# A change to a kernel

A Trainium2 kernel in Tile. Each change is traced through the code before it is run; then its result is given, and at the end why.

## The inputs

From the reference program:

~~~python
kernel_name = 'mk_xattn_ffn_d1_seqx_r4_3b9cda'
~~~

The reference program's inputs, by name, type and shape:

~~~text
x: float32 [8, 256, 512]
ctx_2048: float32 [8, 256, 512]
mask_Bx1x2048_fk1: float32 [8, 1, 512]
L0_xattn_Wq: float32 [256, 256]
L0_xattn_bq: float32 [256]
L0_xattn_Wk: float32 [256, 256]
L0_xattn_bk: float32 [256]
L0_xattn_Wv: float32 [256, 256]
L0_xattn_bv: float32 [256]
L0_ffn_router_w: float32 [8, 512]
L0_ffn_shared_gate: float32 [352, 512]
L0_ffn_shared_up: float32 [352, 512]
L0_ffn_shared_down: float32 [512, 352]
L0_ffn_w_gate: float32 [8, 352, 512]
L0_ffn_w_up: float32 [8, 352, 512]
L0_ffn_w_down: float32 [8, 512, 352]
~~~

## The kernel

This version passes the check below. Parts that the changes do not touch are left out, as marked.

~~~python
from collections import deque
from contextlib import ExitStack
import concourse.bass as bass
import concourse.tile as tile
from concourse import mybir
from concourse.masks import make_identity, make_upper_triangular
from concourse._compat import with_exitstack
F32 = mybir.dt.float32
BF16 = mybir.dt.bfloat16
I32 = mybir.dt.int32
AF = mybir.ActivationFunctionType
ALU = mybir.AluOpType
AX = mybir.AxisListType
PSUM = bass.MemoryType.PSUM
P = 128
B, C, T = 8, 256, 512
HEADS, HD = 16, 16
E, I = 8, 352
NKC = T // P
ICH = [(0, 128), (128, 128), (256, 96)]
ECH = [(0, 128), (128, 128), (I - 128, 128)]
BIG = 1.0e6
EPS = 1e-5
NG = 4
NSTEP = 4
NB = B - 1
ROWS = 2 * NB * P
NT = 2 * 2 * NB + E - 1
# ... lines 29 to 46 left out
    w_up: bass.AP,
    w_down: bass.AP,
    out: bass.AP,
):
    nc = tc.nc
    ctx.enter_context(tc.manual_schedule())
    def pool(name, bufs, **kw):
        return ctx.enter_context(tc.tile_pool(name=name, bufs=bufs, **kw))
    const = pool("const", 1)
    wts = pool("wts", 1)
    one = pool("one", 1)
# ... lines 58 to 68 stand in the diff
        if turn[0]:
            nc.vector.tensor_copy(dst, ps)
        else:
            nc.scalar.copy(dst, ps)
    S = {}
    def load_batch(b, queues=None):
        q1, q2 = queues or (nc.sync, nc.sync)
        xt = two.tile([P, 2, T], F32, tag="x", name=f"x{b}")
        q1.dma_start(out=xt, in_=x[b].rearrange("(h p) t -> p h t", p=P))
        mb = one.tile([P, T], F32, tag="mb", name=f"mb{b}")
        q2.dma_start(out=mb, in_=mask[b, 0].partition_broadcast(P))
        ct = one.tile([P, 2, T], F32, tag="ctx", name=f"ctx{b}")
# ... lines 81 to 87 stand in the diff
    load_batch(0, (nc.sync, nc.scalar))
    wk_nat, wv_nat = load_square(Wk), load_square(Wv)
    ident = const.tile([P, P], F32, name="ident")
# ... lines 91 to 97 stand in the diff
        for a in range(2):
            row = NG * side + 2 * a
            nc.scalar.dma_start(out=bnat[row : row + 2, :, a, :], in_=by_group[a])
    alpha = const.tile([P, 2, 2, NG // 2], F32, name="alpha")
    beta = const.tile([P, 2, 2], F32, name="beta")
    mine = const.tile([P, 2], F32, name="mine")
    pt = ps_m.tile([P, 2, 2, NG // 2], F32, tag="mm", name="pt")
    nc.tensor.transpose(
        pt.rearrange("p s a c -> p (s a c)"), bnat.rearrange("r j a d -> r (j a d)"), ident[: 2 * NG, : 2 * NG]
    )
    nc.vector.tensor_scalar(alpha[:, 0], pt[:, 0], 0.25, None, ALU.mult)
    nc.vector.tensor_copy(alpha[:, 1], pt[:, 1])
    for a in range(2):
        r = HD * (1 - a)
        R0, R1, R2 = (rowis[:, r + i : r + i + 1] for i in range(3))
        nc.vector.tensor_reduce(mine[:, a : a + 1], rowis[:, HD * a : HD * a + HD], AX.X, ALU.add)
        nc.vector.tensor_scalar(beta[:, 0, a : a + 1], R0, -BIG, None, ALU.mult)
        nc.vector.tensor_add(beta[:, 1, a : a + 1], R0, R1)
        for R, big in ((R1, -BIG), (R0, BIG)):
            nc.vector.scalar_tensor_tensor(
                alpha[:, 0, a], R.to_broadcast([P, 2]), big, alpha[:, 0, a], ALU.mult, ALU.add
# ... lines 119 to 128 left out
    before = const.tile([P, P], BF16, name="before")
    make_upper_triangular(nc, before, 1.0, diag=False)
# ... lines 131 to 133 left out
    upto = const.tile([P, E, E], F32, name="upto")
    nc.gpsimd.memset(upto, 0.0)
    for e in range(E):
        nc.gpsimd.memset(base0[:, e : e + 1], float(ROWS * e))
        nc.gpsimd.memset(upto[:, e, : e + 1], 1.0)
    tv = const.tile([P, NT], F32, name="tv")
    nc.gpsimd.iota(tv, [[1, NT]], channel_multiplier=0, allow_small_or_imprecise_dtypes=True)
    HIT = const.tile([P, NB, 2, 2, E], F32, name="HIT")
    POS = const.tile([P, NB, 2, 2], F32, name="POS")
    WT = const.tile([P, NB, 2, 2], F32, name="WT")
    HZ = []
    for i in range(2):
        HZ.append(const.tile([P, I], BF16, name=f"hz{i}"))
    bvb = const.tile([P, C], F32, name="bvb")
    NM = []
    for i in range(2):
        nm = const.tile([P, NSTEP, P], F32, name=f"nm{i}")
        nc.gpsimd.memset(nm, 0.0)
        NM.append(nm)
    xs = dram.tile([E * ROWS, T], BF16, name="xs")
    gu16 = dram.tile([E, 2, I, T], BF16, name="gu16")
    d16 = dram.tile([E, T, I], BF16, name="d16")
    ys = dram.tile([NT * P, T], F32, name="ys")
    ACC = [[dram.tile([P, T], F32, name=f"accd{b}_{tt}") for tt in range(2)] for b in range(NB)]
    WqT = wts.tile([P, 2, 2, 4, 2, HD], F32, name="WqT")
    WkT = wts.tile([P, 2, 2, 4, 2, HD], F32, name="WkT")
    WvT = wts.tile([P, 2, C], F32, name="WvT")
    def turn_square(nat):
        pt = ps_m.tile([P, 2, 2, P], F32, tag="mm", name="pt")
        for kc in range(2):
            for oh in range(2):
                nc.tensor.transpose(pt[:, kc, oh, :], nat[:, oh, kc * P : (kc + 1) * P], ident)
        return pt.rearrange("p k o c -> p k (o c)")
    guT = wts.tile([P, E, 2, NKC, I], BF16, name="guT")
    dT = wts.tile([P, E, 3, T], BF16, name="dT")
# ... lines 169 to 175 stand in the diff
            nc.tensor.transpose(pt[:, kc, :], nat[:, kc * P : (kc + 1) * P], ident[:E, :E])
        nc.vector.tensor_copy(sguT[:, 1, :, I:], pt)
# ... lines 178 to 184 stand in the diff
                for kc in range(NKC):
                    nc.tensor.transpose(pt[:, kc, :n], nat[:n, kc * P : (kc + 1) * P], ident[:n, :n])
# ... lines 187 to 193 stand in the diff
                for ic, (i0, n) in enumerate(ICH):
                    nc.tensor.transpose(pt[:n, ic, :], nat[:, i0 : i0 + n], ident)
                cols = slice(hc * P, (hc + 1) * P)
                evacuate(dst[:, 0:2, cols], pt[:, 0:2, :])
                evacuate(dst[: ICH[2][1], 2, cols], pt[: ICH[2][1], 2, :])
            return go
        def of(gate, up, down, gu, d):
            for m, W in ((0, gate), (1, up)):
                for ic in range(3):
                    yield lambda W=W, m=m, ic=ic: up_rows(W, gu[:, m], ic)
            for hc in range(NKC):
                yield lambda hc=hc: down_rows(down, d, hc)
        todo = list(of(shared_gate, shared_up, shared_down, sguT, sdT))
        ahead = deque()
        def one_more():
            while todo and len(ahead) < 3:
                ahead.append(todo.pop(0)())
            ahead.popleft()()
        return [(0.5, one_more)] * len(todo)
    def expert_weights():
# ... lines 214 to 217 left out
        def turned(e, i):
            if i < 2:
                nc.sync.dma_start_transpose(out=guT[:, e, i], in_=gu16[e, i])
            else:
                nc.sync.dma_start_transpose(out=dT[:, e, 0:2], in_=d16[e, :, : 2 * P])
                nc.sync.dma_start_transpose(out=dT[:, e, 2], in_=d16[e, :, I - P :])
                nc.gpsimd.memset(dT[: 3 * P - I, e, 2], 0.0)
        return [[lambda e=e, i=i, f=f: f(e, i) for e in range(E) for i in range(3)] for f in (cast, turned)]
    def norm_stats(row):
        mv = four.tile([P, 2], F32, tag="mv", name="mv")
        st = two.tile([P, 6], F32, tag="st", name="st")
        nc.vector.bn_stats(st, row)
        nc.vector.bn_aggr(mv, st)
        ve = two.tile([P, 1], F32, tag="ve", name="ve")
        nc.vector.tensor_scalar(ve, mv[:, 1:2], EPS, None, ALU.add)
        rs = four.tile([P, 1], F32, tag="rs", name="rs")
        nc.gpsimd.tensor_tensor(rs, ve, mhalf, ALU.pow)
        return mv, rs
    def mask_context(b):
        s = S[b]
        for i in range(2):
            nc.gpsimd.tensor_mul(s["ctx"][:, i, :], s["ctx"][:, i, :], s["mb"])
    def start_stats(b, i):
        s = S[b]
        s["stats", i] = norm_stats(s["x"][:, i, :])
    def start_norm(b, engine):
        s = S[b]
# ... lines 245 to 251 stand in the diff
        if only in (None, 0):
            V = two.tile([P, 4, HEADS // 2, 3, HD], F32, tag="V", name=f"V{b}")
            nc.gpsimd.memset(V[:, :, :, 1, :].rearrange("p s h d -> p (s h) d"), 1.0)
            S[b]["V"] = V
        V = S[b]["V"]
        ct = S[b]["ctx"]
        by_pair = lambda t: t.rearrange("p (h o d) -> p o h d", o=2, d=HD)
        for sc in range(4) if only is None else [only]:
            ps = ps_m.tile([P, C], F32, tag="mm", name="psv")
            for kc in range(2):
                nc.tensor.matmul(
                    ps, ct[:, kc, sc * P : (sc + 1) * P], WvT[:, kc, :], start=(kc == 0), stop=(kc == 1)
                )
            for odd in range(2):
                nc.vector.scalar_tensor_tensor(
                    V[:, sc, :, 2 * odd, :],
                    by_pair(bvb)[:, odd], mcol[:, b * 4 + sc : b * 4 + sc + 1], by_pair(ps)[:, odd],
                    ALU.mult, ALU.add,
                )
    QK = {}
    EXTRA = {}
    def extra_rows(G, side, engine):
        b, g = divmod(G, NG)
        if True:
            for a in range(2):
                t = three.tile([P, T], F32, tag="extra", name=f"extra{side}_{G + a}")
                engine.tensor_scalar(
                    t, S[b]["mb"], alpha[:, side, a, g // 2 : g // 2 + 1], beta[:, side, a : a + 1],
                    ALU.mult, ALU.add,
                )
                EXTRA[G + a, side] = t
    def project_qk(G, side):
        b, g = divmod(G, NG)
        W, rhs = ((WqT, S[b]["xm"]), (WkT, S[b]["ctx"]))[side]
        ps = ps_m.tile([P, T], F32, tag="mm", name="psk" if side else "psq")
        for kc in range(2):
            nc.tensor.matmul(
                ps, W[:, kc, g // 2].rearrange("p j a d -> p (j a d)"), rhs[:, kc, :],
                start=(kc == 0), stop=(kc == 1),
            )
        for a in range(2):
            t = four.tile([P, T], F32, tag="qk"[side], name=f"{'qk'[side]}{G + a}")
            nc.vector.scalar_tensor_tensor(
                t, ps, mine[:, a : a + 1], EXTRA.pop((G + a, side)), ALU.mult, ALU.add
            )
            QK.setdefault(G + a, []).append(t)
    def row_max(G, tci, half, tag="s1"):
        q, k = QK[G]
        ps = ps_s.tile([P, 2, T], F32, tag=tag, name=tag)
        for jj in range(2):
            r = slice(32 * (2 * half + jj), 32 * (2 * half + jj) + 32)
            nc.tensor.matmul(ps[:, jj, :], q[r, tci * P : (tci + 1) * P], k[r, :], start=True, stop=True)
        c0 = 64 * half + HD * (1 - G % 2) + 2
        nc.vector.reduce_max(NM[G % 2][:, tci, c0 : c0 + 33 : 32], ps, axis=AX.X)
    def take_max(G):
        q, _ = QK[G]
        ps = ps_m.tile([P, T], F32, tag="mm", name="psn")
        for tci in range(NSTEP):
# ... lines 310 to 312 left out
    def exp_scores(G, sc, half):
        q, k = QK[G]
        if (G, sc) not in ET:
            ET[G, sc] = {}
        ps = ps_s.tile([P, 2, T], F32, tag="s2", name="s2")
        for jj in range(2):
            r = slice(32 * (2 * half + jj), 32 * (2 * half + jj) + 32)
            nc.tensor.matmul(ps[:, jj, :], k[r, sc * P : (sc + 1) * P], q[r, :], start=True, stop=True)
        e = three.tile([P, 2, T], F32, tag="e", name="e")
        nc.scalar.activation(e, ps, AF.Exp)
        ET[G, sc][half] = e
    AVT = {}
    def attend(G, sc):
        b, g = divmod(G, NG)
        V = S[b]["V"]
        if sc == 0:
            AVT[G] = ps_av.tile([P, T], F32, tag="av", name="av")
        et = ET.pop((G, sc))
        for j in (2, 3, 0, 1):
            nc.tensor.matmul(
                AVT[G][32 * j : 32 * j + 32, :],
                V[:, sc, 2 * g + j // 2, j % 2 : j % 2 + 2, :].rearrange("p o d -> p (o d)"),
                et[j // 2][:, j % 2, :],
                start=(sc == 0),
                stop=(sc == NSTEP - 1),
            )
    UT = {}
    def divide_copy(G):
        u = one.tile([P, T], F32, tag="u", name=f"u{G}")
        nc.scalar.copy(u, AVT.pop(G))
        UT[G] = u
    OT = {}
    def divide(G):
        b, g = divmod(G, NG)
        u = UT.pop(G)
        ps = ps_m.tile([P, NSTEP, P], F32, tag="mm", name="psd")
        for tci in range(NSTEP):
            nc.tensor.transpose(ps[:, tci, :], u[:, tci * P : (tci + 1) * P], ident)
        if g % 2 == 0:
            OT[b, g // 2] = one.tile([P, NSTEP, 2, 4, HD], F32, tag="O", name=f"O{G}")
        blocks = ps.rearrange("p c (h k d) -> p (c h) k d", k=4, d=HD)
        rd = two.tile([P, 2 * NSTEP, 2, 1], F32, tag="rd16", name="rd")
        nc.vector.reciprocal(rd[:, :, :, 0], blocks[:, :, 1:3, 0])
        m = mcol[:, 4 * b : 4 * b + 4].rearrange("p (c o) -> p c o", o=1)
        by_c = rd.rearrange("p (c h) o x -> p c (h o x)", h=2)
        nc.vector.tensor_mul(by_c, by_c, m.to_broadcast([P, NSTEP, 4]))
        for o in range(2):
            nc.vector.tensor_mul(
                OT[b, g // 2][:, :, g % 2, o::2, :],
                ps.rearrange("p c (h k d) -> p c h k d", k=4, d=HD)[:, :, :, 3 * o, :],
                rd.rearrange("p (c h) o x -> p c h o x", h=2)[:, :, :, o, :].to_broadcast([P, NSTEP, 2, HD]),
            )
    def residual(b, tt):
        s = S[b]
        ps = ps_m.tile([P, T], F32, tag="mm", name="psx")
# ... lines 368 to 374 stand in the diff
        S[b]["tstats", tt] = norm_stats(S[b]["acc", tt])
    def token_norm(b, tt):
        s = S[b]
# ... lines 378 to 384 stand in the diff
    def late(tag):
        if tag not in LATE:
            LATE[tag] = one.tile([P, 4, T], BF16, tag=tag, name="late_" + tag)
        return LATE[tag]
    def turn_tokens(b, tt):
# ... lines 390 to 396 stand in the diff
        for kc in range(NKC):
            nc.tensor.transpose(ps[:, kc, :], xn[:, kc * P : (kc + 1) * P], ident)
        cols = slice(tt * P, (tt + 1) * P)
        nc.scalar.copy(s["xT"][:, :, cols], ps)
        if b >= NB:
            nc.gpsimd.tensor_copy(s["xTb"][:, :, cols], s["xT"][:, :, cols])
        else:
            s["xnb", tt] = two.tile([P, T], BF16, tag="xnb", name="xnb")
            nc.gpsimd.tensor_copy(s["xnb", tt], xn)
    def route(b):
        sm = lambda nm, n=E: one.tile([P, 2, n], F32, tag="r_" + nm, name=nm)
# ... lines 408 to 410 left out
        def logits():
            ps = ps_m.tile([P, 2, E], F32, tag="mm", name="psr")
            for tt in range(2):
                nc.tensor.transpose(ps[:, tt, :], S[b]["logT"][:, tt * P : (tt + 1) * P], ident[:E, :E])
# ... lines 415 to 421 left out
        def weights():
# ... lines 423 to 426 left out
        def pick(i):
            left = t["w"] if i == 0 else t["left"]
            best = sm("best", 1)
            t[i] = hit = HIT[:, b, i] if b < NB else sm(f"hit{i}")
# ... lines 431 to 433 left out
        def first(i):
            first, hit = sm("first", 1), t[i]
            nc.vector.reduce_max(first[:, :, 0], hit, axis=AX.X)
            nc.vector.tensor_tensor(hit, hit, wide(first), ALU.is_equal)
            if i == 0:
                t["left"] = sm("left")
                nc.vector.scalar_tensor_tensor(t["left"], hit, -2.0, t["w"], ALU.mult, ALU.add)
        def combine():
            nc.vector.tensor_add(t[0], t[0], t[1])
            comb16 = one.tile([P, 2, E], BF16, tag="r_comb16", name="comb16")
            nc.vector.tensor_mul(comb16, t["w"], t[0])
            comb = sm("comb")
            nc.vector.tensor_scalar(comb, comb16, 0.5, None, ALU.mult)
            S[b]["comb"] = comb
        def of_choice(x):
            return x.rearrange("p (o t) e -> p o t e", o=1).to_broadcast([P, 2, 2, E])
        def share():
            w16 = one.tile([P, 2, E], BF16, tag="r_comb16", name="comb16")
            nc.vector.tensor_copy(w16, t["w"])
            part = one.tile([P, 2, 2, E], F32, tag="r_part", name="part")
            nc.vector.scalar_tensor_tensor(part, HIT[:, b], 0.5, of_choice(w16), ALU.mult, ALU.mult)
            nc.vector.reduce_sum(WT[:, b], part, axis=AX.X)
            t["h16"] = h16 = one.tile([P, 2, E], BF16, tag="r_h16", name="h16")
            nc.vector.tensor_add(h16, t[0], t[1])
        def count():
            h16 = t["h16"]
            ps = ps_m.tile([P, 3, E], F32, tag="mm", name="psc")
            nc.tensor.matmul(ps[:, 0], before, h16[:, 0], start=True, stop=True)
            nc.tensor.matmul(ps[:, 1], before, h16[:, 1], start=True, stop=False)
# ... lines 463 to 467 left out
            nc.vector.tensor_tensor(
                row, ps[:, 0:2], start.rearrange("p (o e) -> p o e", o=1).to_broadcast([P, 2, E]), ALU.add
            )
            NEXT[0] = two.tile([P, E], F32, tag="r_next", name="next")
            nc.vector.tensor_add(NEXT[0], start, ps[:, 2])
        def place():
            part = one.tile([P, 2, 2, E], F32, tag="r_part", name="part")
            nc.vector.tensor_mul(part, HIT[:, b], of_choice(t["row"]))
            nc.vector.reduce_sum(POS[:, b], part, axis=AX.X)
            at = two.tile([P, 2, 2], I32, tag="r_at", name="at")
            nc.vector.tensor_copy(at, POS[:, b])
            for tt in range(2):
                for i in range(2):
                    nc.gpsimd.indirect_dma_start(
                        xs[:, :], bass.IndirectOffsetOnAxis(ap=at[:, i, tt : tt + 1], axis=0),
                        S[b]["xnb", tt][:, :], None,
                    )
        return [
            (0.15, logits), (0.0, shift), (0.0, weights), (0.0, lambda: pick(0)), (0.0, lambda: first(0)),
            (0.0, lambda: pick(1)), (0.0, lambda: first(1)),
        ] + ([(0.0, share), (0.4, count), (0.0, place)] if b < NB else [(0.0, combine)])
    NEXT = [base0]
    M = {}
    def expert_map():
        sm = lambda nm, n: one.tile([P] + n, F32, tag="m_" + nm, name=nm)
# ... lines 493 to 495 left out
        def tiles():
            n = t["n"] = sm("n", [E])
            nc.vector.tensor_sub(n, NEXT[0], base0)
            full = sm("wide", [E, 2 * NB])
            thr = row8(tv[:, : 2 * NB]).to_broadcast([P, E, 2 * NB])
            nc.vector.tensor_scalar(n, n, 1.0 / P, None, ALU.mult)
            nc.vector.tensor_tensor(full, col(n).to_broadcast([P, E, 2 * NB]), thr, ALU.is_gt)
            nc.vector.reduce_sum(n, full, axis=AX.X)
        def ends():
            part = sm("part", [E, E])
            nc.vector.tensor_mul(part, upto, row8(t["n"]).to_broadcast([P, E, E]))
            t["end"] = end = sm("end", [E])
            nc.vector.reduce_sum(end, part, axis=AX.X)
            t["shift"] = shift = sm("shift", [E])
            nc.vector.tensor_sub(shift, end, t["n"])
            nc.vector.scalar_tensor_tensor(shift, shift, float(P), base0, ALU.mult, ALU.subtract)
        def experts():
            t["past"] = past = sm("wide", [NT, E - 1])
            nc.vector.tensor_tensor(
                past, row8(t["end"][:, : E - 1]).to_broadcast([P, NT, E - 1]),
# ... lines 516 to 519 left out
            M["e"] = ei = one.tile([P, NT], I32, tag="m_ei", name="ei")
            nc.vector.tensor_copy(ei, e)
        def rows():
# ... lines 523 to 528 left out
            nc.vector.scalar_tensor_tensor(r, tv, float(P), r, ALU.mult, ALU.subtract)
            M["row"] = ri = one.tile([P, NT], I32, tag="m_ri", name="ri")
            nc.vector.tensor_scalar(ri, r, float((E * ROWS) - P), None, ALU.min)
        def back():
            flat = "p b i t -> p (b i t)"
            part = sm("wide", [4 * NB, E])
            nc.vector.tensor_mul(
                part, HIT.rearrange("p b i t e -> p (b i t) e"), row8(t["shift"]).to_broadcast([P, 4 * NB, E])
            )
            y = sm("y", [4 * NB])
            nc.vector.reduce_sum(y, part, axis=AX.X)
            M["y"] = yi = one.tile([P, NB, 2, 2], I32, tag="m_yi", name="yi")
            nc.vector.tensor_add(yi.rearrange(flat), y, POS.rearrange(flat))
        return [(0.0, f) for f in (tiles, ends, experts, rows, back)]
    def expert_tiles():
# ... lines 544 to 546 left out
        def registers(what, t, engine, most):
            if t % PIECE == 0:
                n = min(PIECE, NT - t)
                _, rs = nc.values_load_multi_w_load_instructions(
                    M[what][0:1, t : t + n], engines=(engine,), min_val=0, max_val=most
                )
                M[what, engine] = {**M.get((what, engine), {}), **{t + i: r for i, r in enumerate(rs)}}
            return M[what, engine][t]
        def fetch(t):
            if t < NT:
                row = registers("row", t, mybir.EngineType.SP, E * ROWS - P)
                XT[t] = late("ctx")[:, t % 4, :].rearrange("p (k n) -> p k n", n=P)
                nc.sync.dma_start_transpose(out=XT[t], in_=xs[bass.ds(row, P), :])
# ... lines 560 to 567 stand in the diff
                        ps, xT[:, kc, :], guT[:, bass.ds(e, 1), m, kc, :].rearrange("p o i -> p (o i)"),
                        start=(kc == 0), stop=(kc == NKC - 1),
                    )
            th = two.tile([P, I], F32, tag="th", name="eth")
            nc.scalar.activation(th, pg, AF.Tanh, scale=0.5)
# ... lines 573 to 579 stand in the diff
            evacuate(HT[t], ps)
# ... lines 581 to 593 stand in the diff
        for t in range(NT + 2):
            if t == 0:
                todo.append((0.0, lambda: [fetch(i) for i in range(AHEAD)]))
            if t < NT:
                todo.append((1.3, lambda t=t: gate_up_of(t)))
            if 2 <= t:
                todo.append((0.7, lambda t=t: down_of(t - 2)))
            if 1 <= t <= NT:
                todo.append((0.2, lambda t=t: turn_h(t - 1)))
# ... lines 603 to 609 stand in the diff
            for g, i in ((both[:, 0, :], 0), (both[:, 1, :], 1)):
                nc.gpsimd.indirect_dma_start(
                    g, None, ys[:, :], bass.IndirectOffsetOnAxis(ap=M["y"][:, b, i, tt : tt + 1], axis=0)
                )
        def add(b, tt):
            a, *gs = S[b].pop(("back", tt))
            for i, g in enumerate(gs):
                nc.vector.scalar_tensor_tensor(a, g, WT[:, b, i, tt : tt + 1], a, ALU.mult, ALU.add)
            nc.sync.dma_start(out=out[b, tt * P : (tt + 1) * P, :], in_=a)
        tiles = [(b, tt) for b in range(NB) for tt in range(2)]
        todo = [lambda: fetch(*tiles[0])]
        for this, nxt in zip(tiles, tiles[1:] + [None]):
            def go(this=this, nxt=nxt):
                if nxt:
                    fetch(*nxt)
# ... lines 625 to 631 stand in the diff
        def product(ps, m, ic, more=0):
# ... lines 633 to 644 stand in the diff
            t["th"] = th
        def first():
            nc.vector.scalar_tensor_tensor(hs[e][:, 0:2, :], t["th"], 1.0, t[1], ALU.add, ALU.mult)
# ... lines 648 to 655 stand in the diff
            nc.vector.scalar_tensor_tensor(hs[e][:n, 2, :], th[:n, :], 1.0, t["gu"][:n, 1, :], ALU.add, ALU.mult)
# ... lines 657 to 739 stand in the diff
    for nat, dst, scale in ((wq_nat, WqT, 0.25), (wk_nat, WkT, 1.0)):
        pt = turn_square(nat)
        for kc in range(2):
            for a in range(2):
                by_row = pt[:, kc, :].rearrange("p (c a j d) -> p c a j d", c=2, a=2, j=4)[:, :, a]
                at = dst[:, kc, :, :, a, :]
                if scale == 1.0:
                    nc.scalar.copy(at, by_row)
                else:
                    nc.scalar.mul(at, by_row, scale)
# ... lines 750 to 756 stand in the diff
    nc.tensor.transpose(pt, mnat, ident[: B * 4, : B * 4])
    nc.vector.tensor_copy(mcol, pt)
    nc.sync.dma_start(out=bvb, in_=bv.partition_broadcast(P))
    project_qk(0, 0)
    extra_rows(0, 1, nc.vector)
    project_qk(0, 1)
    for r in range(8 + LEAD):
        row_max(r // 8, r % 8 // 2, r % 2, ("s1", "s2")[r % 2])
        if r % 2 == 1 and r < 8:
            project_v(0, r // 2)
        if r == 7:
            take_max(0)
        if r == 0:
# ... lines 770 to 775 stand in the diff
    nc.gpsimd.memset(blank, 0.0)
    def clear(e):
        nc.sync.dma_start(
# ... lines 779 to 803 stand in the diff
                st, half = divmod(h, 2)
                R = 8 * (G + 1) + h + LEAD
# ... lines 806 to 830 stand in the diff
                    mask_context(b + 1)
                if g == 1 and h in (2, 3) and b + 1 < B:
# ... lines 833 to 844 stand in the diff
    def some(n):
        for _ in range(min(n, len(behind))):
            behind.popleft()()
    attend(last - 1, NSTEP - 1)
    divide_copy(last - 1)
    some(3)
    divide(last - 1)
    some(3)
    residual(B - 1, 1)
    token_stats(B - 1, 1)
    some(3)
    token_norm(B - 1, 1)
# ... lines 857 to 863 stand in the diff
    for _, go in back:
        go()
_INS = [
    "x", "ctx_2048", "mask_Bx1x2048_fk1",
    "L0_xattn_Wq", "L0_xattn_bq", "L0_xattn_Wk", "L0_xattn_bk", "L0_xattn_Wv", "L0_xattn_bv",
    "L0_ffn_router_w", "L0_ffn_shared_gate", "L0_ffn_shared_up", "L0_ffn_shared_down",
    "L0_ffn_w_gate", "L0_ffn_w_up", "L0_ffn_w_down",
]
_OUTS = [((B, C, T), "float32")]
def kernel(**inputs):
# ... lines 874 to 880 left out
    for name in _INS:
        a = _np.ascontiguousarray(inputs[name])
        arrays[f"in_{name}_dram"] = a
        args.append(nc.dram_tensor(f"in_{name}_dram", a.shape, _mybir.dt.from_np(a.dtype), kind="ExternalInput").ap())
    for i, (shape, dtype) in enumerate(_OUTS):
        dt = _mybir.dt.from_np(_np.dtype(dtype))
        args.append(nc.dram_tensor(f"out_{i}_dram", shape, dt, kind="ExternalOutput").ap())
# ... lines 888 to 892 left out
~~~

## The check

Each version is built for the chip and then run in the instruction-level simulator with its race detector on. The run must end, and the outputs must be finite and agree with the reference within bounds. A version can fail by a data race, a semaphore race, a deadlock, NaN or inf, wrong values, a read of memory that it has not written, or a refusal by the build. The simulator fills memory that was never written with NaN and refuses most reads of bytes that still belong to an earlier tile. Tile gives a tile its slot at its first write; tiles of one tag take their slots in the order in which the code first writes them, while other ready work may be reordered; a deadlock over slots is found when the kernel is built.

## Change 1, to the kernel above

~~~diff
--- before.py
+++ after.py
@@ -58,11 +58,17 @@
     two = pool("two", 2)
     three = pool("three", 3)
     four = pool("four", 4)
-    six = pool("six", 6)
+    five = pool("five", 5)
     dram = pool("dram", 1, space=bass.MemoryType.DRAM)
     ps_s = pool("ps_s", 1, space=PSUM)
     ps_av = pool("ps_av", 1, space=PSUM)
-    ps_m = pool("ps_m", 3, space=PSUM)
+    ps_m = pool("ps_m", 2, space=PSUM)
+    ring = [0]
+    def bank(shape, dt, name, own=False):
+        ring[0] = (ring[0] + 1) % 3
+        if own or ring[0] == 0:
+            return ps_m.tile(shape, dt, tag="long", name=name, bufs=1)
+        return ps_m.tile(shape, dt, tag="mm", name=name)
     turn = [0]
     def evacuate(dst, ps):
         turn[0] ^= 1
@@ -81,7 +87,7 @@
         q1.dma_start(out=ct, in_=src[b].rearrange("(h p) t -> p h t", p=P))
         S[b] = {"x": xt, "mb": mb, "ctx": ct}
     def load_square(W):
-        nat = six.tile([P, 2, C], F32, tag="acc", name="wnat")
+        nat = five.tile([P, 2, C], F32, tag="acc", name="wnat")
         nc.scalar.dma_start(out=nat, in_=W.rearrange("(o p) c -> p o c", p=P))
         return nat
     wq_nat = load_square(Wq)
@@ -91,7 +97,7 @@
     make_identity(nc, ident)
     rowis = const.tile([P, 32], F32, name="rowis")
     nc.vector.tensor_reduce(rowis, ident.rearrange("p (j r) -> p r j", j=4), AX.X, ALU.add)
-    bnat = six.tile([2 * NG, 4, 2, HD], F32, tag="acc", name="bnat")
+    bnat = five.tile([2 * NG, 4, 2, HD], F32, tag="acc", name="bnat")
     nc.vector.memset(bnat, 0.0)
     for side, bias in enumerate((bq, bk)):
         by_group = bias.rearrange("(c a j d) -> a c j d", a=2, j=4, d=HD)
@@ -169,7 +175,7 @@
     sguT = wts.tile([P, 2, NKC, I + E], F32, name="sguT")
     sdT = wts.tile([P, 3, T], F32, name="sdT")
     def load_router():
-        nat = six.tile([E, T], F32, tag="acc", name="wnat")
+        nat = five.tile([E, T], F32, tag="acc", name="wnat")
         nc.sync.dma_start(out=nat, in_=router_w)
         pt = ps_m.tile([P, NKC, E], F32, tag="mm", name="pt")
         for kc in range(NKC):
@@ -178,7 +184,7 @@
     def weight_thunks():
         def up_rows(W, dst, ic):
             i0, n = ICH[ic]
-            nat = six.tile([P, T], F32, tag="acc", name="wnat")
+            nat = five.tile([P, T], F32, tag="acc", name="wnat")
             nc.sync.dma_start(out=nat[:n, :], in_=W[i0 : i0 + n, :])
             def go():
                 pt = ps_m.tile([P, NKC, P], F32, tag="mm", name="pt")
@@ -187,7 +193,7 @@
                 evacuate(dst[:, :, i0 : i0 + n], pt[:, :, :n])
             return go
         def down_rows(W, dst, hc):
-            nat = six.tile([P, I], F32, tag="acc", name="wnat")
+            nat = five.tile([P, I], F32, tag="acc", name="wnat")
             nc.sync.dma_start(out=nat, in_=W[hc * P : (hc + 1) * P, :])
             def go():
                 pt = ps_m.tile([P, 3, P], F32, tag="mm", name="pt")
@@ -245,7 +251,7 @@
         s["xm"] = xm = one.tile([P, 2, T], F32, tag="xm", name=f"xm{b}")
         for i in range(2):
             mv, rs = s["stats", i]
-            nc.vector.tensor_scalar(xm[:, i, :], s["x"][:, i, :], mv[:, 0:1], rs, ALU.subtract, ALU.mult)
+            engine.tensor_scalar(xm[:, i, :], s["x"][:, i, :], mv[:, 0:1], rs, ALU.subtract, ALU.mult)
         for i in range(2):
             engine.tensor_mul(xm[:, i, :], xm[:, i, :], s["mb"])
     def project_v(b, only=None):
@@ -368,7 +374,7 @@
         O = OT.pop((b, tt)).rearrange("p c g j d -> p c (g j d)")
         for tci in range(NSTEP):
             nc.tensor.transpose(ps[:, tci * P : (tci + 1) * P], O[:, tci, :], ident)
-        acc = six.tile([P, T], F32, tag="acc", name=f"acc{b}_{tt}")
+        acc = five.tile([P, T], F32, tag="acc", name=f"acc{b}_{tt}")
         nc.vector.tensor_add(acc, s["x"][:, tt, :], ps)
         s["acc", tt] = acc
     def token_stats(b, tt):
@@ -378,7 +384,7 @@
         acc = s["acc", tt]
         mv, rs = s.pop(("tstats", tt))
         xn = one.tile([P, T], F32, tag="rd", name="xn")
-        nc.vector.tensor_scalar(xn, acc, mv[:, 0:1], rs, ALU.subtract, ALU.mult)
+        nc.gpsimd.tensor_scalar(xn, acc, mv[:, 0:1], rs, ALU.subtract, ALU.mult)
         nc.gpsimd.tensor_add(acc, acc, xn)
         s["xn", tt] = xn
     LATE = {}
@@ -390,7 +396,7 @@
         s = S[b]
         xn = s.pop(("xn", tt))
         if tt == 0:
-            s["xT"] = one.tile([P, NKC, C], F32, tag="xT", name=f"xT{b}")
+            s["xT"] = two.tile([P, NKC, C], F32, tag="xT", name=f"xT{b}")
             if b >= NB:
                 s["xTb"] = late("xm")[:, 0:2, :].rearrange("p a (k c) -> p (a k) c", c=C)
         ps = ps_m.tile([P, NKC, P], F32, tag="mm", name="pst")
@@ -560,8 +566,8 @@
         def gate_up_of(t):
             e = registers("e", t, mybir.EngineType.PE, E - 1)
             xT = XT.pop(t)
-            pg = ps_m.tile([P, I], F32, tag="mm", name="eg")
-            pu = ps_m.tile([P, I], F32, tag="mm", name="eu")
+            pg = bank([P, I], F32, "eg")
+            pu = bank([P, I], F32, "eu")
             for kc in range(NKC):
                 for m, ps in ((0, pg), (1, pu)):
                     nc.tensor.matmul(
@@ -573,7 +579,7 @@
             nc.vector.scalar_tensor_tensor(HZ[t % 2], th, 1.0, pu, ALU.add, ALU.mult)
             fetch(t + AHEAD)
         def turn_h(t):
-            ps = ps_m.tile([P, 3, P], BF16, tag="mm", name="pht")
+            ps = bank([P, 3, P], BF16, "pht")
             for ic, (i0, n) in enumerate(ECH):
                 nc.tensor.transpose(ps[:, ic, :], HZ[t % 2][:, i0 : i0 + n], identb)
             HT[t] = two.tile([P, 3, P], BF16, tag="hT", name="hT")
@@ -581,13 +587,13 @@
         def down_of(t):
             e = M["e", mybir.EngineType.PE][t]
             ht = HT.pop(t)
-            ps = ps_m.tile([P, T], F32, tag="mm", name="ey")
+            ps = bank([P, T], F32, "ey")
             for ic in range(3):
                 nc.tensor.matmul(
                     ps, ht[:, ic, :], dT[:, bass.ds(e, 1), ic, :].rearrange("p o t -> p (o t)"),
                     start=(ic == 0), stop=(ic == 2),
                 )
-            y = six.tile([P, T], F32, tag="acc", name="ey")
+            y = five.tile([P, T], F32, tag="acc", name="ey")
             nc.scalar.copy(y, ps)
             nc.sync.dma_start(out=ys[t * P : (t + 1) * P, :], in_=y)
         todo = []
@@ -603,7 +609,7 @@
         return todo
     def gather_back():
         def fetch(b, tt):
-            a = six.tile([P, T], F32, tag="acc", name="back")
+            a = five.tile([P, T], F32, tag="acc", name="back")
             nc.sync.dma_start(out=a, in_=ACC[b][tt])
             both = two.tile([P, 2, T], F32, tag="x", name="yg")
             S[b]["back", tt] = a, both[:, 0, :], both[:, 1, :]
@@ -625,7 +631,7 @@
                 add(*this)
             todo.append(go)
         return [(0.0, f) for f in todo]
-    def gate_up(get, gu, dt, tag, hs, e, b):
+    def gate_up(get, gu, dt, tag, hs, e, b, own=False):
         t = {}
         chunks = ICH if e is None else ECH
         unit = 0.44 if dt == BF16 else 1.72
@@ -633,12 +639,12 @@
             i0, n = chunks[ic]
             n += more
             xT = get()
-            for kc in range(NKC):
-                nc.tensor.matmul(
+            return [
+                lambda kc=kc: nc.tensor.matmul(
                     ps, gu[:, m, kc, i0 : i0 + n], xT[:, kc, :], start=(kc == 0), stop=(kc == NKC - 1)
                 )
-        def whole(m):
-            t[m] = ps_m.tile([P, 2, C], F32, tag="mm", name="pg" if m == 0 else "pu")
+                for kc in range(NKC)
+            ]
         def gate():
             th = two.tile([P, 2, C], F32, tag="th", name="th")
             nc.scalar.activation(th, t[0], AF.Tanh, scale=0.5)
@@ -648,8 +654,9 @@
         n = chunks[2][1]
         def rest(m):
             if m == 0:
-                t["gu"] = ps_m.tile([P, 2, C], F32, tag="mm", name="pgu")
-            product(t["gu"][:n, m, :], m, 2) if e is not None or m == 0 else product(t["gu"][: n + E, m, :], m, 2, E)
+                hs[e] = two.tile([P, 3, C], dt, tag="h" + tag, name="h", bufs=1 if dt == F32 else 2)
+                t["gu"] = bank([P, 2, C], F32, "pgu", own)
+            return product(t["gu"][:n, m, :], m, 2) if e is not None or m == 0 else product(t["gu"][: n + E, m, :], m, 2, E)
         def last():
             th = two.tile([P, C], F32, tag="th", name="th")
             nc.scalar.activation(th[:n, :], t["gu"][:n, 0, :], AF.Tanh, scale=0.5)
@@ -657,83 +664,108 @@
             if e is None:
                 S[b]["logT"] = logT = one.tile([E, C], F32, tag="logT", name="logT")
                 nc.scalar.copy(logT, t["gu"][n : n + E, 1, :])
-        def part(m, ic, *more):
-            def go():
-                if ic == 0:
-                    whole(m)
-                product(t[m][:, ic, :], m, ic)
-                for f in more:
-                    f()
-            return unit, go
-        def begin():
-            hs[e] = two.tile([P, 3, C], dt, tag="h" + tag, name="h", bufs=1 if dt == F32 else 2)
-            rest(0)
-        return [
-            (unit, begin), (unit, lambda: (rest(1), last())),
-            part(0, 0), part(0, 1, gate), part(1, 0), part(1, 1, first),
-        ]
-    def down(b, h, d, e, tt):
+        def part(m, ic):
+            if ic == 0:
+                t[m] = bank([P, 2, C], F32, "pg" if m == 0 else "pu", own)
+            return product(t[m][:, ic, :], m, ic)
+        def fine(begin, end=None):
+            todo = []
+            def go(kc):
+                if kc == 0:
+                    todo.extend(begin())
+                todo[kc]()
+                if kc == NKC - 1 and end:
+                    end()
+            return [(unit / NKC, lambda kc=kc: go(kc)) for kc in range(NKC)]
+        return (
+            fine(lambda: rest(0)) + fine(lambda: rest(1), last)
+            + fine(lambda: part(0, 0)) + fine(lambda: part(0, 1), gate)
+            + fine(lambda: part(1, 0)) + fine(lambda: part(1, 1), first)
+        )
+    def down(b, get, d, e, tt, own=False):
         s = S[b]
-        ps = ps_m.tile([P, T], F32, tag="mm", name="psy")
-        for ic, (i0, n) in enumerate(ICH if e is None else ECH):
+        t = {}
+        chunks = ICH if e is None else ECH
+        def go(ic):
+            i0, n = chunks[ic]
+            if ic == 0:
+                t[0] = bank([P, T], F32, "psy", own)
             nc.tensor.matmul(
-                ps, h[:n, ic, tt * P : (tt + 1) * P], d[:n, ic, :], start=(ic == 0), stop=(ic == 2)
+                t[0], get()[:n, ic, tt * P : (tt + 1) * P], d[:n, ic, :], start=(ic == 0), stop=(ic == 2)
             )
-        acc = s["acc", tt]
-        scale = 0.5 if e is None else s["comb"][:, tt, e : e + 1]
-        nc.vector.scalar_tensor_tensor(acc, ps, scale, acc, ALU.mult, ALU.add)
-    def ffn_units(b):
+            if ic == 2:
+                acc = s["acc", tt]
+                scale = 0.5 if e is None else s["comb"][:, tt, e : e + 1]
+                nc.vector.scalar_tensor_tensor(acc, t[0], scale, acc, ALU.mult, ALU.add)
+        return [(0.86 if e is None else 0.22, lambda ic=ic: go(ic)) for ic in range(3)]
+    def shared_units(b, own):
         hs = {}
+        units = gate_up(lambda: S[b]["xT"], sguT, F32, "s", hs, None, b, own)
+        for tt in range(2):
+            units += down(b, lambda: hs[None], sdT, None, tt, own)
+            if b < NB:
+                def keep(tt=tt):
+                    nc.sync.dma_start(out=ACC[b][tt], in_=S[b]["acc", tt])
+                us, go = units.pop()
+                units.append((us, lambda go=go, keep=keep: (go(), keep())))
+        return units
+    def dense_units(b):
+        hs = {}
+        def joined(parts, n):
+            return [
+                (sum(us for us, _ in parts[i : i + n]), lambda i=i: [go() for _, go in parts[i : i + n]])
+                for i in range(0, len(parts), n)
+            ]
         def gu_of(e):
-            if e is None:
-                return gate_up(lambda: S[b]["xT"], sguT, F32, "s", hs, e, b)
-            return gate_up(lambda: S[b]["xTb"], guT[:, e], BF16, "", hs, e, b)
+            return joined(gate_up(lambda: S[b]["xTb"], guT[:, e], BF16, "", hs, e, b), NKC)
         def down_of(e):
-            d = sdT if e is None else dT[:, e]
-            cost = 2.6 if e is None else 0.66
-            return [(cost, lambda tt=tt: down(b, hs[e], d, e, tt)) for tt in range(2)]
+            return joined(down(b, lambda: hs[e], dT[:, e], e, 0) + down(b, lambda: hs[e], dT[:, e], e, 1), 3)
         def store(tt):
             nc.sync.dma_start(out=out[b, tt * P : (tt + 1) * P, :], in_=S[b]["acc", tt])
-        def keep(tt):
-            nc.sync.dma_start(out=ACC[b][tt], in_=S[b]["acc", tt])
         short = deque(route(b))
-        def mixed(parts):
-            todo = []
-            for i, part in enumerate(parts):
-                todo.append(part)
-                if i >= 1:
-                    for _ in range(2 if i >= 2 else 1):
-                        if short:
-                            todo.append(short.popleft())
-            return todo + list(short)
-        if b < NB:
-            d = down_of(None)
-            return mixed(gu_of(None) + [(d[tt][0], lambda tt=tt: (d[tt][1](), keep(tt))) for tt in range(2)])
-        units = [None] + list(range(E))
-        todo = mixed(gu_of(None) + down_of(None) + gu_of(0) + gu_of(1))
-        for before, e in zip(units[1:], units[3:]):
-            todo += down_of(before) + gu_of(e)
-        todo += down_of(units[-2])
-        last = down_of(units[-1])
-        todo += [
-            (last[tt][0], lambda tt=tt: (last[tt][1](), store(tt))) for tt in range(2)
-        ]
+        fine = shared_units(b, False)
+        units = joined(fine[:24], NKC) + joined(fine[24:], 3) + gu_of(0) + gu_of(1)
+        todo = []
+        for i, part in enumerate(units):
+            todo.append(part)
+            if i >= 1:
+                for _ in range(2 if i >= 2 else 1):
+                    if short:
+                        todo.append(short.popleft())
+        for e in range(E):
+            d = down_of(e)
+            if e == E - 1:
+                d = [(us, lambda tt=tt, go=go: (go(), store(tt))) for tt, (us, go) in enumerate(d)]
+            todo += d + (gu_of(e + 2) if e + 2 < E else [])
         return todo
     last = B * NG
     LEAD = 2
     STEPS = 8 * NG
-    def fixed(g, h):
-        us = 1.3 + 0.45 + (1.8 if g % 2 == 0 and h in (2, 4) else 0) + (0.45 if g == 1 and h >= 4 else 0)
-        return us + (0.5 if h in (1, 6) or g % 2 == 0 and h in (4, 7) else 0)
+    SHARED = [
+        (8, 1), (9, 3), (10, 1), (11, 3),
+        (13, 3), (15, 3), (17, 2),
+        (23, 3), (24, 1), (25, 2), (27, 2),
+        (29, 1), (31, 2), (STEPS + 1, 1), (STEPS + 4, 1), (STEPS + 7, 1),
+    ]
+    SOONER = [
+        (8, 2), (9, 3), (10, 3), (11, 4), (12, 1), (13, 3), (14, 1), (15, 4), (16, 3),
+        (17, 1), (18, 1), (19, 1), (20, 1), (21, 1), (22, 1),
+    ]
+    def spread(plan, items, at):
+        items = [go for _, go in items]
+        for n, count in at:
+            while len(plan) <= n:
+                plan.append([])
+            for _ in range(count):
+                plan[n].append(items.pop(0))
+        assert not items
     def deal(plan, items, first, end):
-        room = [max(0.3, 3.5 - fixed(*divmod(n, 8))) for n in range(first, end)]
-        upto = [sum(room[: i + 1]) / sum(room) for i in range(len(room))]
-        total, us, n = sum(x for x, _ in items), 0.0, 0
+        total, us, n = sum(x for x, _ in items), 0.0, first
         for x, go in items:
             us += x
-            while n + 1 < len(room) and us > upto[n] * total + 0.01:
+            while n + 1 < end and us > (n + 1 - first) / (end - first) * total + 0.01:
                 n += 1
-            plan[first + n].append(go)
+            plan[n].append(go)
     for i in range(2):
         start_stats(0, i)
     extra_rows(0, 0, nc.vector)
@@ -750,7 +782,7 @@
     nc.scalar.copy(WvT, turn_square(wv_nat))
     start_norm(0, nc.vector)
     mask_context(0)
-    mnat = six.tile([B * 4, P], F32, tag="acc", name="mnat")
+    mnat = five.tile([B * 4, P], F32, tag="acc", name="mnat")
     nc.sync.dma_start(out=mnat, in_=mask.rearrange("b o (c p) -> (b o c) p", p=P))
     mcol = const.tile([P, B * 4], F32, name="mcol")
     pt = ps_m.tile([P, B * 4], F32, tag="mm", name="pt")
@@ -770,6 +802,7 @@
             load_router()
     weights = weight_thunks()
     casts, turns = expert_weights()
+    V_AT = [(1, 4), (2, 4), (3, 2), (3, 4)]
     KEPT = 3
     behind = []
     blank = two.tile([P, T], BF16, tag="xnb", name="blank")
@@ -779,25 +812,33 @@
             out=xs[e * ROWS : (e + 1) * ROWS, :].rearrange("(n p) t -> p n t", p=P),
             in_=blank.rearrange("p (o t) -> p o t", o=1).to_broadcast([P, ROWS // P, T]),
         )
+    later = []
     for b in range(B):
-        plan = [[] for _ in range(STEPS)]
+        plan = later + [[] for _ in range(STEPS - len(later))]
         if b == 0:
-            deal(plan, [(1.0, lambda e=e: clear(e)) for e in range(E)], 8, STEPS)
-            deal(plan, weights, 0, STEPS)
+            spread(plan, [(1.0, lambda e=e: clear(e)) for e in range(E)], [(3 * e + 8, 1) for e in range(E)])
+            spread(plan, weights, [(n, 1) for n in (7, 11, 13, 15, 16, 23, 24, 27, 29, 31)])
         if 1 <= b <= 4:
             for n in range(6):
                 plan[5 * n + 1].append(casts.pop(0))
         if 2 <= b <= 5:
             for n in range(6):
                 plan[5 * n + 3].append(turns.pop(0))
+        if 0 < b:
+            short = route(b - 1)
         if 0 < b < B - 1:
-            deal(plan, ffn_units(b - 1), 7, 22)
+            spread(plan, short, [(n, 1) for n in range(13, 23)])
+            spread(plan, shared_units(b - 1, True), SHARED)
         elif b == B - 1:
-            deal(plan, ffn_units(b - 1), 7, 15)
-            deal(plan, expert_map(), 14, 17)
+            spread(plan, short, [(12, 2), (13, 2), (14, 2), (15, 2), (16, 1), (17, 1)])
+            spread(plan, expert_map(), [(17, 1), (18, 2), (19, 1), (27, 1)])
+            spread(plan, shared_units(b - 1, True), SOONER)
             tiles = expert_tiles()
             behind = tiles[-3 * KEPT - 3 :]
-            deal(plan, tiles[: -3 * KEPT - 3], 17, STEPS)
+            plan[20].append(tiles.pop(0)[1])
+            deal(plan, tiles[: -3 * KEPT - 3], 21, STEPS)
+        later = plan[STEPS:]
+        plan = plan[:STEPS]
         for g in range(NG):
             G = NG * b + g
             for h in range(8):
@@ -806,25 +847,19 @@
                 if R // 8 < last:
                     row_max(R // 8, (R % 8) // 2, R % 2)
                 exp_scores(G, st, 1 - half)
+                if half == 0 and st > 0:
+                    attend(G, st - 1)
+                if G > 0 and h == 0:
+                    attend(G - 1, NSTEP - 1)
+                    divide_copy(G - 1)
                 if h == 8 - LEAD and G + 1 < last:
                     take_max(G + 1)
-                if half == 0 and st > 0:
-                    attend(G, st - 1)
                 if G > 0:
                     pb, pg = divmod(G - 1, NG)
-                    if h == 0:
-                        attend(G - 1, NSTEP - 1)
-                        divide_copy(G - 1)
-                    elif h == 1:
+                    if h == 1:
                         divide(G - 1)
-                    elif h == 4 and pg % 2 == 1:
-                        residual(pb, pg // 2)
-                    elif h == 5 and pg % 2 == 1:
-                        token_stats(pb, pg // 2)
-                    elif h == 6 and pg % 2 == 1:
-                        token_norm(pb, pg // 2)
-                    elif h == 7 and pg % 2 == 1:
-                        turn_tokens(pb, pg // 2)
+                    elif pg % 2 == 1:
+                        {2: residual, 4: token_stats, 5: token_norm, 7: turn_tokens}.get(h, lambda *_: None)(pb, pg // 2)
                 if g == 0 and h == 5 and b + 1 < B:
                     load_batch(b + 1)
                 if g == 1 and h == 0 and b + 1 < B:
@@ -833,12 +868,12 @@
                     start_stats(b + 1, h - 2)
                 if g == 1 and h == 5 and b + 1 < B:
                     start_norm(b + 1, nc.gpsimd)
-                if g == 1 and h >= 4 and b + 1 < B:
-                    project_v(b + 1, h - 4)
+                if (g, h) in V_AT and b + 1 < B:
+                    project_v(b + 1, V_AT.index((g, h)))
                 if g % 2 == 0 and h in (0, 2) and G + 2 < last:
                     extra_rows(G + 2, h // 2, nc.gpsimd)
-                if g % 2 == 0 and h in (2, 4) and G + 2 < last:
-                    project_qk(G + 2, h // 2 - 1)
+                if g % 2 == 0 and h in (3, 5) and G + 2 < last:
+                    project_qk(G + 2, (h - 3) // 2)
                 for go in plan[8 * g + h]:
                     go()
     behind = deque(go for _, go in behind)
@@ -857,7 +892,7 @@
     some(99)
     turn_tokens(B - 1, 1)
     back = deque(gather_back())
-    for us, go in ffn_units(B - 1):
+    for us, go in dense_units(B - 1):
         go()
         if us > 0.3 and back:
             back.popleft()[1]()
~~~

### Trace

1. The diff in order.
- `six` becomes `five`: tag `acc` loses one 2 KiB slot per partition.
- `ps_m` goes from three slots to two, plus `bank`, which adds tag `long` with `bufs=1`.
- `start_norm` and `token_norm` put a `tensor_scalar` on another engine.
- `xT` moves from `one` to `two`.
- Expert tiles take PSUM through `bank`.
- `gate_up` and `down` become single-matmul items. `shared_units` runs with `own=True` and is placed by `SHARED` or `SOONER`; `dense_units` joins the pieces again.
- In the main loop, attend comes before take_max, residual moves to h=2, token_stats to 4, token_norm to 5, project_v to `V_AT`, and project_qk to h=3 and 5.

2. PSUM. Tags `s1` and `s2` are [P,2,512] fp32, two 2 KiB banks each, which makes four. `av` is one, `mm` two and `long` one. The total is eight, the figure the Trainium skill gives.

3. SBUF. `acc` saves 2048 bytes. A second `xT` costs 4*256*4 = 4096. Net growth is 2048 bytes per partition. Allocations are left out, so no total can be formed.

4. Engines. `nc.gpsimd.tensor_scalar(xn, acc, mv[:, 0:1], rs, ...)` reads `acc`, `mv` and `rs`, all SBUF tiles. `start_norm` reads `x`, also SBUF. The rule that GpSimd cannot touch PSUM is not met.

5. Plan counts. `gate_up` gives 6*4 = 24 items and two `down` calls give 6, so 30.
- `SHARED` sums to 1+3+1+3+3+3+2+3+1+2+2+1+2+1+1+1 = 30.
- `SOONER` sums to 2+3+3+4+1+3+1+4+3 = 24 through step 16, then six ones, so 30.
- Route has 10 items, matching both lists. `expert_map` has 5 and its list gives 1+2+1+1 = 5. Weights are 3+3+4 = 10 against ten places.
No `assert not items` fires.

6. Are names written before they are read? `turn_tokens(b-1, 1)` runs at h=7 of g=0, before the first shared item at step 8, so `xT` is whole. `logT` comes with item 8: step 11 under `SHARED` against `logits` at 13, and step 10 under `SOONER` against 12. `place` of batch 6 is at 17, ahead of `expert_map` there; `rows` is at 19 and the first fetch at 20. These close.

7. Lifetimes in `acc`. `acc{b}_0` is born at step 18 of batch b and kept when item 27 runs, at step 31 of b+1. `acc{b}_1` is born at step 2 of b+1 and kept at step 39, which is step 7 of b+2. Together with both tiles of the next batch, at most four are live in five slots. `xT` is born at step 23 and last read at step 27 of the next batch, so two slots serve. Tag `hs` has one slot, freed at step 7 and rewritten at step 8.

8. Does the new ctx load block project_qk? At g=0, h=5, `load_batch(b + 1)` stands before `project_qk(G + 2, 1)`, which reads the old `ctx`, a one-slot tag. The load waits on the sync queue for a PE read written later. That matmul needs `WkT` and the old `ctx`, and its vector consumer needs `EXTRA` rows; neither needs the new load. The wait is across engines and has no return edge.

9. `extra`: four tiles are made at h=0 and 2 in three slots. The fourth waits on GpSimd for the vector read at h=3. The printed lines between add no printed GpSimd result that this read needs. Lines of `pick` are left out, so that part cannot be fully closed.

10. Tag `long` in batches 1 to 6. `shared_units(b - 1, True)` takes pgu, pg, pu, psy0 and psy1 one after another. `last()` reads pgu before pg is written, `gate` reads pg before pu is written, and `first` reads pu before psy0 is written. Main-loop tiles use `mm`. No expert tile runs there, so each holder of `long` finishes before the next. This closes.

11. Batch 7. Running totals of `SOONER`: step 16 ends item 24; steps 17, 18 and 19 run psy0 with ic 0, 1, 2; steps 20, 21 and 22 run psy1 with ic 0, 1, 2. So psy1 holds the only `long` slot from step 20 until `scalar_tensor_tensor(acc, t[0], ...)` in step 22.

12. Does another user of `long` appear in between? `deal(plan, tiles[: -3 * KEPT - 3], 21, STEPS)` starts at 21, and its items follow the shared item of that step. NT = 28+7 = 35. All tile items come to about 77 us; roughly 69 remain after `behind` is cut off. One of eleven steps takes about 6.3 us. Step 21 therefore holds several tiles' work, beginning with `gate_up_of(0)`.

13. Which tag does `pg` get? `ring[0]` advances on own calls too. Batches 1 to 6 make 6*5 = 30 calls, counting those carried in `later`; batch 7 has made 5 by step 20. 35 mod 3 = 2, so `pg = bank([P, I], F32, "eg")` moves the ring to 0 and takes `long`. Even with another phase, three consecutive `bank` calls hit `long` once, and step 21 has more than three.

14. The order on PE is: psy1 ic=0, psy1 ic=1, then pg kc=0 of expert tile 0, and only later psy1 ic=2. The first write of pg needs the slot of psy1. Its release needs the ic=2 matmul and the vector read after it. Unlike step 8, waiter and needed work are on the same engine, with the needed matmul behind the waiter.

15. Could reordering save it? The kernel enters `tc.manual_schedule()`, which points to the written order being kept per engine. The Trainium skill states that PE matmuls start and complete in program order and that only LDWEIGHTS is pulled ahead, so the chip does not lift ic=2 over pg. Only a builder moving ic=2 earlier would break the cycle.

16. The remaining place, `dense_units`, joins each `down` into one item, so psy never spans another. In `gate_up` only one `bank` tile is live at a time, and `logits` takes one `mm` slot. No cycle there.

17. Weighing: counts, engines, bank total and the other lifetimes hold. The certain conflict in written order is psy1, open over steps 20 to 22 in the one-slot `long`, against `pg` at step 21. The slot can never be released ahead of the PE instruction waiting for it, so the forecast is a deadlock over slots found at the build. The remaining doubt is whether the builder reorders PE work.

Verdict before the run: it deadlocks (chance of passing: 12 in 100).

### Result

The version deadlocked.

~~~text
DeadlockException: Deadlock detected!
Tile eg_5904 (needed by I-5906, InstMatmult from kernel.py::573) is waiting for a slot of tag 'long' of pool 'ps_m' (bufs=1); all of that tag's slots are held by psy_5667.
If the tiles on a line above must be live at the same time, raise bufs= for their tag or give some of them another tag.
  line 923, in kernel: with _tile.TileContext(nc) as tc:
~~~

## Trying a fix

Step 14 of the trace found it. The message's psy_5667 is psy1, holding the sole slot of `long` from step 20 to 22; eg_5904 is pg, dealt from step 21. Its matmul I-5906 stands before psy1's last one in the written TensorE order.

~~~diff
--- before.py
+++ after.py
@@ -750,5 +750,5 @@
     SOONER = [
         (8, 2), (9, 3), (10, 3), (11, 4), (12, 1), (13, 3), (14, 1), (15, 4), (16, 3),
-        (17, 1), (18, 1), (19, 1), (20, 1), (21, 1), (22, 1),
+        (17, 1), (18, 1), (19, 1), (20, 3),
     ]
     def spread(plan, items, at):
~~~

`SOONER` still gives 24 + 3 + 3 = 30 items, but psy1 now opens and closes in step 20, before the first fetch and before any expert tile at 21. Its three matmuls and the vector read depend on nothing later. No space is added. Inside each expert item the `bank` tiles close by themselves. The remaining risk is a second fault among the left-out lines that this early deadlock hid. Chance of passing: 85 in 100.

The patched version passed the check.

The pass confirms that closing psy1 within step 20 removes the deadlock, and that no second fault hid behind it for the check; the patched version was not run on a chip. The patch cures the fault. It gives up only the spreading of psy1's matmuls over steps 20 to 22 in batch 7. `SHARED` needs no mending, since no expert tile runs beside it.

## Why change 1 failed

On an in-order engine, the first write of the next holder of a full tag must not stand ahead of anything that the release of the slot needs. Here `pg`'s first matmul stood ahead of psy1's last one on TensorE. The rule is slot exclusivity, from the check, joined to the written order under `tc.manual_schedule()`. Before the change `down` issued all three matmuls and their vector reader in one call, so no expert tile could come between them, and `mm` had three slots.

On a chip. The build stops while the instructions are being ordered, so no program exists and nothing reaches a chip.

The trace in hindsight. The forecast was right. Step 14 decided it, on the counts of steps 11 to 13; 24 items, 35 calls, about 77 and 69 us and about 6.3 us per step all hold. One clause of step 7 is false, though harmless: tag `hs` is not rewritten at step 8. `rest(0)` calls `tile()` for it there but does not write it, and the first write is in `last()`, at step 11 under `SHARED` and step 10 under `SOONER`. Step 15 leaned on `manual_schedule()` by name, and the result supports that reading. Step 3 could form no total, step 8 argued that the load at `h == 5` closes no cycle, and step 9 rested partly on left-out `pick` lines; the patched version, unchanged in all three places, passed and settles them for the check.

To carry over. When an accumulation is cut into items dealt over several steps, check every tile of the same tag that is first written while all slots of the tag are held. Under `manual_schedule()`, for at least one of those slots nothing that its release needs, neither the last matmul nor the reader nor what they depend on, may stand behind that write in the same engine's queue, or behind work that waits for it. A last use on another engine may be written later if it does not depend on the waiting write.
